# A change to a kernel

A Trainium2 kernel in raw Bass. Each change is traced through the code before it is run; then its result is given, and at the end why.

## The inputs

From the reference program:

~~~python
kernel_name = 'mk_macaron_d1_jaxref_r8_33ad34'
_drawn_inputs = setup_inputs
def setup_inputs(seed: int=0):
    np.random.seed(seed)
    _w = jnp.asarray
    def _L0_attn_setup():
        import jax, jax.numpy as jnp
        import numpy as np
        D_MODEL = 256
        NUM_HEADS = 16
        HEAD_DIM = D_MODEL // NUM_HEADS
        SCALE = HEAD_DIM ** (-0.5)
        ALPHA = 1.0
        key = jax.random.key(seed)
        ks = jax.random.split(key, 9)
        B, T = (2, 256)
        s = 0.02
        w = lambda k: jax.random.normal(k, (D_MODEL, D_MODEL), jnp.float32) * s
        b = lambda k: jax.random.normal(k, (D_MODEL,), jnp.float32) * s
        return {'x': jax.random.normal(ks[0], (B, T, D_MODEL), jnp.float32), 'q_w': w(ks[1]), 'q_b': b(ks[2]), 'k_w': w(ks[3]), 'k_b': b(ks[4]), 'v_w': w(ks[5]), 'v_b': b(ks[6]), 'o_w': w(ks[7]), 'o_b': b(ks[8])}
    _L0_attn_in = _L0_attn_setup()
    def _L0_ffn_setup():
        import jax, jax.numpy as jnp
        import numpy as np
        TOPK = 2
        NORM_TOPK = True
        SCALE = 1.0
        EPS = 1e-09
        key = jax.random.key(seed)
        ks = jax.random.split(key, 9)
        h, i, E = (256, 128, 16)
        std = 0.02
        return {'x': jax.random.normal(ks[0], (1, 256, h), jnp.float32), 'Wr': jax.random.normal(ks[1], (E, h), jnp.float32) * std, 'bias': jnp.zeros((E,), jnp.float32), 'Wg': jax.random.normal(ks[2], (E, h, i), jnp.float32) * std, 'Wu': jax.random.normal(ks[3], (E, h, i), jnp.float32) * std, 'Wd': jax.random.normal(ks[4], (E, i, h), jnp.float32) * std, 'sWg': jax.random.normal(ks[5], (h, i), jnp.float32) * std, 'sWu': jax.random.normal(ks[6], (h, i), jnp.float32) * std, 'sWd': jax.random.normal(ks[7], (i, h), jnp.float32) * std}
    _L0_ffn_in = _L0_ffn_setup()
    _d = {'L0_attn_x': _L0_attn_in['x'], 'L0_attn_q_w': _L0_attn_in['q_w'], 'L0_attn_q_b': _L0_attn_in['q_b'], 'L0_attn_k_w': _L0_attn_in['k_w'], 'L0_attn_k_b': _L0_attn_in['k_b'], 'L0_attn_v_w': _L0_attn_in['v_w'], 'L0_attn_v_b': _L0_attn_in['v_b'], 'L0_attn_o_w': _L0_attn_in['o_w'], 'L0_attn_o_b': _L0_attn_in['o_b'], 'L0_ffn_Wr': _L0_ffn_in['Wr'], 'L0_ffn_bias': _L0_ffn_in['bias'], 'L0_ffn_Wg': _L0_ffn_in['Wg'], 'L0_ffn_Wu': _L0_ffn_in['Wu'], 'L0_ffn_Wd': _L0_ffn_in['Wd'], 'L0_ffn_sWg': _L0_ffn_in['sWg'], 'L0_ffn_sWu': _L0_ffn_in['sWu'], 'L0_ffn_sWd': _L0_ffn_in['sWd']}
    _x0 = _d['L0_attn_x']
    _d['L0_attn_x'] = jax.random.normal(jax.random.fold_in(jax.random.key(seed), 1), (2, 512, 256), dtype=_x0.dtype)
    del _x0
    return _d
def setup_inputs(seed=0):
    import zlib
    import numpy as np
    out = dict(_drawn_inputs(seed))
    spreads = {'L0_ffn_bias': (0.0, 0.8)}
    factors = {'L0_attn_q_w': 8.0,
     'L0_attn_q_b': 64.0,
     'L0_attn_k_w': 8.0,
     'L0_attn_k_b': 22.548,
     'L0_attn_v_b': 8.0,
     'L0_attn_o_b': 2.954,
     'L0_ffn_Wr': 7.39,
     'L0_ffn_Wg': 6.784,
     'L0_ffn_Wu': 6.694,
     'L0_ffn_Wd': 6.69,
     'L0_ffn_sWg': 4.845,
     'L0_ffn_sWu': 4.753,
     'L0_ffn_sWd': 4.769}
    for name, (base, spread) in spreads.items():
        noise = np.random.default_rng([zlib.crc32(name.encode()), seed]).standard_normal(out[name].shape)
        drawn = base * np.exp(spread * noise) if base else spread * noise
        out[name] = jnp.asarray(drawn.astype(out[name].dtype))
    for name, factor in factors.items():
        out[name] = (out[name] * factor).astype(out[name].dtype)
    return out
~~~

## The kernel

This version passes the check below. Parts that the changes do not touch are left out, as marked.

~~~python
from contextlib import ExitStack
import concourse.bass as bass
from concourse import mybir
ALU = mybir.AluOpType
ACT = mybir.ActivationFunctionType
AX = mybir.AxisListType
F32 = mybir.dt.float32
F32R = mybir.dt.float32r
BF16 = mybir.dt.bfloat16
F16 = mybir.dt.float16
I32 = mybir.dt.int32
# ... lines 12 to 18 stand in the diff
    N = B * SEQ
    NT = N // P
    KT = D // P
    NP_ = NT // 2
    H, HD = 16, 16
    QT = SEQ // P
    NB = (2 * N + E * (P - 1)) // P
    G = 4
    NG = B * H // G
    RING = 4
# ... lines 29 to 32 left out
    XW = D + 1
    NOWHERE = 1 << 29
    STK = 6 * HD
    STM = STK + 2
    STD = STM + 3
    VW = HD + 1
    assert (P, KT, F, NB, QT) == (128, 2, 128, 31, 4)
# ... lines 40 to 46 stand in the diff
        def sb(name, shape, dt=F32, to=ctx):
            return to.enter_context(nc.sbuf_tensor(name, shape, dt))
        def sem(name):
            return ctx.enter_context(nc.semaphore(name))
        bank = [ctx.enter_context(nc.psum_tensor(f"bank{i}", [P, 512], F32)) for i in range(8)]
        wh = sb("wh", [P, E + 1, WE], F32R)
        r0 = ExitStack()
        w_raw = sb("w_raw", [P, E + 1, WE], F32, r0)
        r0.close()
        wl = sb("wl", [P, E + 1, WE], F32R)
        rw = [sb(f"rw_{i}", [P, KT, E], F32R) for i in "hl"]
        rw_s = sb("rw_s", [P, KT, E])
        res = sb("res", [P, NT, D])
# ... lines 60 to 67 left out
        mv = sb("mv", [P, NT, 2])
        rstd = sb("rstd", [P, NT])
        dev = sb("dev", [P, NT])
        warm = sb("warm", [P, 1])
# ... lines 72 to 77 stand in the diff
        ob = sb("ob", [P, D])
        rb = sb("rb", [P, E])
        dn = sb("dn", [P, E])
# ... lines 81 to 87 left out
        gate = sb("gate", [P, 2, NT])
        nblk = sb("nblk", [P, E])
        base = sb("base", [P, E])
# ... lines 91 to 94 left out
        r1 = ExitStack()
        xnT = [sb(f"xnT_{i}", [P, KT, N], F32R, r1) for i in "hl"]
        r1.close()
        r1 = ExitStack()
        sb("below_wa", [P, 2 * KT * N], F32, r1)
        r0 = ExitStack()
        wa_raw = [sb(f"wa_raw{j}", [P, KT, D], F32, r0) for j in "qkv"]
        r0.close()
        wa_l = [sb(f"wa{j}_l", [P, KT, D], F32R, r1) for j in "qkv"]
        wa = [[sb(f"wa{j}_h", [P, KT, D], F32R, r1), wa_l[j]] for j in range(3)]
        r1.close()
        ct = [sb(f"ct{i}", [P, 1280]) for i in range(6)]
        r2 = ExitStack()
        yg = [sb(f"yg{i}", [P, 2, D], F32, r2) for i in range(4)]
        xb = [sb(f"xb{i}", [P, XW], F32, r2) for i in range(RING)]
        yi = [sb(f"yi{i}", [P, 1], U32, r2) for i in range(2 * RING)]
        xT = [[sb(f"xT{j}_{i}", [P, KT, P], F32R, r2) for i in "hl"] for j in range(2)]
        sg = [sb(f"sg{i}", [P, F], F32, r2) for i in range(2)]
        hm = [sb(f"hm{i}", [P, F], F32, r2) for i in range(2)]
        hT = [[sb(f"hT{j}_{i}", [P, P], F32R, r2) for i in "hl"] for j in range(2)]
        ysb = [sb(f"ysb{i}", [P, D], F32, r2) for i in range(RING)]
        zeros = sb("zeros", [P, XW], F32, r2)
        lgT = sb("lgT", [E, N], F32, r2)
        lg = sb("lg", [P, NT, E], F32, r2)
        pr = sb("pr", [P, NT, E], F32, r2)
        tmp = sb("tmp", [P, NT, E], F32, r2)
        oh = sb("oh", [P, 2, NT, E], F32, r2)
# ... lines 122 to 128 stand in the diff
        r3 = ExitStack()
        pq = [sb(f"pq{i}", [P, 512], F32, r3) for i in range(2)]
        part = [sb(f"part{j}", [P, 3, SEQ], BF16, r3) for j in range(3)]
        for t in (0, NT // 2):
            part.append(xn[:, t:t + 4, :].rearrange("p t d -> p (t d)")[:, 0:3 * SEQ // 2].bitcast(BF16)
                        .rearrange("p (i t) -> p i t", i=3))
        r3.close()
        r3 = ExitStack()
        junk = [sb(f"junk{i}", [P, 512], BF16, r3) for i in range(3)]
        negm = [sb(f"negm{i}", [P, 2, G * QT], BF16, r3) for i in range(2)]
        mmax = [sb(f"mmax{i}", [P, G * QT], F32, r3) for i in range(2)]
        mT = [sb(f"mT{i}", [2 * G * QT, P], BF16, r3) for i in range(2)]
        rc = sb("rc", [P, QT, G], F32, r3)
        osb = [sb(f"osb{i}", [P, 512], F32, r3) for i in range(2)]
        wo_h = sb("wo_h", [P, KT, D], F32R, r3)
        r0 = ExitStack()
        wo_raw = sb("wo_raw", [P, KT, D], F32, r0)
        r0.close()
        wo = [wo_h, sb("wo_l", [P, KT, D], F32R, r3)]
        r3.close()
        sb("below_v", [P, 3584], F32)
        V = sb("V", [P, NT, H * VW + 16])
        s_x = [sem(f"s_x{r}") for r in range(NP_)]
        s_small = sem("s_small")
        s_const = sem("s_const")
# ... lines 154 to 157 left out
        s_rw = sem("s_rw")
# ... lines 159 to 189 left out
        s_ysh = sem("s_ysh")
        s_ye = sem("s_ye")
# ... lines 192 to 203 stand in the diff
        s_qk = sem("s_qk")
        s_ph = sem("s_ph")
        s_pr = sem("s_pr")
        s_pm = sem("s_pm")
# ... lines 208 to 225 left out
        s_wo = sem("s_wo")
        s_o = sem("s_o")
# ... lines 228 to 234 stand in the diff
        off = [512, 1024, 896]
        LEAD = 6
# ... lines 237 to 239 left out
        def three(eng, to, xs, ws, ins):
            terms = [(k, a, b) for k in range(KT) for a, b in ((0, 0), (0, 1), (1, 0))] if ins is None else ins
            for i, (k, a, b) in enumerate(terms):
                mm = eng.matmul(to, xs(k, a), ws(k, b), start=i == 0, stop=i == len(terms) - 1)
# ... lines 244 to 251 left out
        def _(sp):
            def load_x(r):
                sp.dma_start(res[:, 2 * r:2 * r + 2, :], x_v[:, 2 * r:2 * r + 2, :]).then_inc(s_x[r], 16)
            def load_expert(q):
                sp.dma_start(w_raw[:, order[q], :], experts[order[q]]).then_inc(s_w[q], 16)
            for r in range(NP_):
                load_x(r)
            sp.dma_start(rw_s[:], r_w).then_inc(s_small, 16)
            sp.dma_start(rb[:], r_b.partition_broadcast(P)).then_inc(s_small, 16)
# ... lines 261 to 268 stand in the diff
                load_expert(q)
            sp.wait_ge(s_zero, 3)
            sp.dma_start(slots_x.rearrange("(p a) d -> p a d", p=P),
                         zeros[:, None, :].to_broadcast([P, NB, XW])).then_inc(s_fill, 16)
            for q in range(6, E + 1):
                load_expert(q)
            def blocks(f):
                def load(q, r):
                    sp.dma_start(xb[r][:], slots_x[bass.ds((q * RING + r) * P, P), :]).then_inc(s_xb[r], 16)
                def step(q, r):
                    sp.wait_ge(s_xt, q * RING + (r + f * NB + 1))
                    sp.wait_ge(s_yi, q * RING + (r + f * NB + 1))
                    load(q + 1, r)
                for i in range(4):
                    sp.wait_ge(s_sc[i], 16 * NT // 2 * (f + 1))
                for b in range(RING):
                    load(0, b)
                with sp.Fori(0, NB // RING - 1) as n:
# ... lines 287 to 290 left out
            def load_results(f):
                for r in range(RING):
                    sp.wait_ge(s_ys[r], 16 * ((NB - r + RING - 1) // RING) * (f + 1))
                rows_v = results.rearrange("(f k t p) d -> f t p k d", f=2, k=2, p=P)
                for t in range(NT):
                    if t >= 4:
                        sp.wait_ge(s_cmb, NT * f + t - 3)
                    sp.dma_start(yg[t % 4][:], rows_v[f, t]).then_inc(s_yg[t % 4], 16)
            def attention():
                def store_parts(it):
                    sp.wait_ge(s_pl, it + 1)
                    c, m, op = it // 4, it // 2 % 2, it % 2
                    sp.dma_start(parts_d[op, m, c].rearrange("i p t -> p i t"), part[it % 5][:])\
                        .then_inc(s_pd[it], 16)
                def load_stacks(g):
                    c, hg = g // 4, g % 4
                    for it in (4 * c + hg // 2 * 2, 4 * c + hg // 2 * 2 + 1):
                        sp.wait_ge(s_pd[it], 16)
                    if g >= 3:
                        sp.wait_ge(s_st, 3 * G * (g - 2))
                    for op, stk in ((1, stk_k), (0, stk_q)):
                        row = 0
                        for a, n in ((0, 3), (1, 2), (2, 1)):
                            src = parts_d[op, hg // 2, c].rearrange("i (d h) t -> d i h t", d=HD)
                            src = src[:, :, hg % 2 * G:(hg % 2 + 1) * G, :].rearrange("d i h t -> d i (h t)")
                            src = src[:, a:a + 1, :].to_broadcast([HD, n, G * SEQ]) if op else src[:, 0:n, :]
                            dst = stk[g % 3][row:row + n * HD, :, :].rearrange("p h t -> p (h t)")
# ... lines 318 to 326 stand in the diff
                    sp.dma_start(dst, mT[g % 2][:]).then_inc(s_mr[g % 2], 16)
                for it in (0, 1):
                    store_parts(it)
                load_stacks(0)
# ... lines 331 to 337 stand in the diff
                    store_parts(it)
                load_stacks(2)
# ... lines 340 to 350 left out
            for t in range(NT):
                sp.wait_ge(s_cmb, NT + t + 1)
                sp.dma_start(out_v[:, t, :], res[:, t, :]).then_inc(s_out, 16)
            sp.wait_ge(s_out, 16 * NT)
        @block.gpsimd
        def _(pool):
            steps = [0]
            def link(ins):
                steps[0] += 1
                ins.then_inc(s_pool, 1)
                pool.wait_ge(s_pool, steps[0])
            pool.memset(eps[:], EPS_LN).then_inc(s_zero, 1)
            pool.memset(zeros[:, 0:D], 0.0).then_inc(s_zero, 1)
            pool.memset(zeros[:, D:XW].bitcast(I32), NOWHERE).then_inc(s_zero, 1)
            link(pool.memset(ident[:], 0.0))
            pool.affine_select(out=ident[:], in_=ident[:], compare_op=ALU.not_equal, fill=1.0, base=0,
                               pattern=[[-1, P]], channel_multiplier=1).then_inc(s_const, 1)
# ... lines 368 to 374 left out
            link(pool.affine_select(out=lt[:], in_=lt[:], compare_op=ALU.is_gt, fill=0.0, base=0,
                                    pattern=[[1, E], [-1, E]], channel_multiplier=0))
            link(pool.memset(ones_b[:], 1.0))
            link(pool.affine_select(out=below_b[:], in_=ones_b[:], compare_op=ALU.is_gt, fill=0.0, base=0,
                                    pattern=[[1, P]], channel_multiplier=-1))
            pool.tensor_copy(ident_b[:], ident[:]).then_inc(s_const, 1)
# ... lines 381 to 386 left out
            def scatter(f):
                for k in range(2):
                    for half in range(2):
# ... lines 390 to 392 left out
                        elif half == 0:
                            pool.wait_ge(s_xn, NP_ * (2 * f + 1))
# ... lines 395 to 400 left out
                        for t in tiles:
                            where = bass.IndirectOffsetOnAxis(ap=slot[:, k, t:t + 1], axis=0)
                            pool.indirect_dma_start(slots_x, where, xn[:, t, :], None)\
                                .then_inc(s_sc[2 * k + half], 16)
            def scatter_results(f):
                def step(b, live):
# ... lines 407 to 409 left out
                    if live[3]:
                        c = b - 3
                        pool.wait_ge(s_ye, f * NB + c + 1)
                        pool.wait_ge(s_yi, f * NB + c + 1)
                        where = bass.IndirectOffsetOnAxis(ap=yi[c % (2 * RING)][:], axis=0)
# ... lines 415 to 448 stand in the diff
            scatter_results(0)
            for it in range(8):
                if it == 3:
                    pool.wait_ge(s_xn, 2 * NP_)
                    pool.wait_ge(s_pl, it)
                    for i in range(3):
                        pool.memset(stk_q[i][STK:STM + 1, :, :], 1.0).then_inc(s_ones, 1)
                    pool.wait_ge(s_ones, 3)
                pool.wait_ge(s_pm, it + 1)
                pool.tensor_tensor(part[it % 5][:, 2, :], pq[it % 2][:], part[it % 5][:, 1, :], ALU.subtract)\
                    .then_inc(s_pl, 1)
            for t in range(NT):
                pool.tensor_tensor(res[:, t, :], res[:, t, :], ob[:], ALU.add).then_inc(s_resb, 1)
            for it in range(3, 8):
                pool.wait_ge(s_pd[it], 16)
            raw = wo_raw[:]
            pool.dma_start(raw, o_w).then_inc(s_wos, 16)
            pool.wait_ge(s_wos, 16)
            link(pool.tensor_copy(wo[0][:], raw))
            pool.tensor_tensor(wo[1][:], raw, wo[0][:].bitcast(F32), ALU.subtract).then_inc(s_wo, 1)
# ... lines 469 to 471 left out
        def _(act):
            def load_table(func):
                act.activation(warm[:], eps[:], func)
            def split_high(q):
                act.wait_ge(s_w[q], 16)
                act.activation(wh[:, order[q], :], w_raw[:, order[q], :], ACT.Copy).then_inc(s_whi, 1)
            def deviation(n, r):
                act.wait_ge(s_mv, NP_ * n + r + 1)
                act.activation(dev[:, 2 * r:2 * r + 2], mv[:, 2 * r:2 * r + 2, 1], ACT.Sqrt, bias=eps[:])\
                    .then_inc(s_dev, 1)
            def turn_high(n, r):
                act.wait_ge(s_tr, NP_ * n + r + 1)
                src = bank[r % 2][:].rearrange("p (k t) -> p k t", k=KT)
                act.activation(xnT[0][:, :, 2 * P * r:2 * P * (r + 1)], src, ACT.Copy).then_inc(s_thi, 1)
            def norm_turns(n, turn):
# ... lines 487 to 494 stand in the diff
                    act.wait_ge(s_hm, j - 1)
                act.activation(sg[par][:], bank[2 + par][:, 0:F], ACT.Silu).then_inc(s_sg, 1)
            def hidden_high(j, par, first):
# ... lines 498 to 500 left out
                act.activation(hT[par][0][:], bank[4 + par][:, 0:P], ACT.Copy).then_inc(s_hth, 1)
            def ffn(f):
                load_table(ACT.Exp)
                for i in range(2):
                    act.wait_ge(s_rt, 2 * f + i + 1)
                    act.activation(lgT[:, i * 512:(i + 1) * 512], bank[2 + i][0:E, :], ACT.Copy).then_inc(s_lt, 1)
                act.wait_ge(s_lg, f + 1)
# ... lines 508 to 520 stand in the diff
                        act.wait_ge(s_xt, f * NB + b + 1)
                        if b < 2:
                            act.wait_ge(s_gu, j - 1)
                        act.activation(xT[b % 2][0][:], bank[b % 2][:, 0:D].rearrange("p (k t) -> p k t", k=KT),
                                       ACT.Copy).then_inc(s_xth, 1)
# ... lines 526 to 528 left out
                        hidden_high(j - 2, j % 2, False)
                over_blocks(step)
# ... lines 531 to 540 stand in the diff
                act.wait_ge(s_qk, it + 1)
                if it >= 5:
                    act.wait_ge(s_pd[it - 5], 16)
                act.activation(part[it % 5][:, 0, :], bank[2 + it % 2][:], ACT.Identity, bias=qkb[:, op, m:m + 1])\
                    .then_inc(s_ph, 1)
            load_table(ACT.Sqrt)
            act.wait_ge(s_qkb, 1)
            for r in range(3):
# ... lines 549 to 562 stand in the diff
                if g >= 2:
                    act.wait_ge(s_otr, g - 1)
                if g == 0:
# ... lines 566 to 571 stand in the diff
                    if n >= 6 and i == 0:
                        act.wait_ge(s_pv, (n - 6) // G + 1)
                    act.activation(ct[n % 6][:, a:b], bank[2 + i][:, 0:b - a], ACT.Exp, bias=dec_b[:] if i else 0.0)\
                        .then_inc(s_exp, 1)
                if n % G == 2 and n > G:
                    out_of_v(n // G - 1)
            out_of_v(NG - 1)
            for r in range(NP_):
# ... lines 580 to 584 left out
        def _(pe):
            def turn(n, r):
                if r >= 2:
                    pe.wait_ge(s_tlo, NP_ * n + r - 1)
# ... lines 589 to 593 left out
            def rows(t):
# ... lines 595 to 608 left out
            def ffn(f, n):
                for r in range(NP_):
                    pe.wait_ge(s_tlo, NP_ * n + r + 1)
# ... lines 612 to 647 left out
                if f == 0:
                    pe.wait_ge(s_wlo_v, len(VEC_LOWS))
                    pe.wait_ge(s_wlo_p, len(POOL_LOWS))
                whl = [w[:].rearrange("p e n -> p (e n)") for w in (wh, wl)]
                at = {}
                def step(b, live):
# ... lines 654 to 673 left out
                    if live[3]:
                        if f or b >= 5:
                            pe.wait_ge(s_ye, n - 4)
                        down(j - 3, (j - 3) % 2, lambda c: whl[c][:, bass.ds(at[b - 3] + KT * GU, D)])
                over_blocks(step)
            pe.wait_ge(s_const, 1)
            for r in range(NP_):
                pe.wait_ge(s_xn, r + 1)
                turn(0, r)
            pe.wait_ge(s_rw, 2)
            pe.wait_ge(s_const, 2)
            ffn(0, 0)
            def v_products(c):
                for t in range(c * QT, (c + 1) * QT):
                    if t >= 2:
                        pe.wait_ge(s_v, t - 1)
                    three(pe, bank[4 + t % 2][:, 0:D], rows(t), lambda k, b: wa[2][b][:, k, :], None)\
                        .then_inc(s_vp, 1)
            def qk_product(it):
                c, m, op = it // 4, it // 2 % 2, it % 2
                if it >= 2:
                    pe.wait_ge(s_pr, it - 1)
                three(pe, bank[2 + it % 2][:], lambda k, a: wa[op][a][:, k, m * P:(m + 1) * P],
                      lambda k, b: xnT[b][:, k, c * SEQ:(c + 1) * SEQ], None).then_inc(s_qk, 1)
            for c in range(B):
                for r in (2 * c, 2 * c + 1):
# ... lines 700 to 706 stand in the diff
                for it in range(4 * c, 4 * c + 4):
                    qk_product(it)
            v_products(1)
            def score(n, i):
                g, u, num = n // G, n % G, QT * n + QT - 1 - i
                if n % G == 0 and i == QT - 1:
# ... lines 713 to 715 left out
                pe.matmul(bank[s_bank[num % 3]][:, 0:(i + 1) * P], stk_k[g % 3][0:STK, u, i * P:(i + 1) * P],
                          stk_q[g % 3][0:STK, u, 0:(i + 1) * P], start=True, stop=True).then_inc(s_s, 1)
            def scores_t(n, i):
# ... lines 719 to 723 left out
                q, k = stk_q[g % 3], stk_k[g % 3]
                if i == 0:
                    pe.matmul(bank[2][:], ident_b[:], dec_d[:, None, :].to_broadcast([P, QT, P]), start=True,
                              stop=False, skip_group_check=True)
                    for j in range(QT):
# ... lines 729 to 743 left out
            def times_v(g, j):
# ... lines 745 to 749 left out
                for behind_it in (False, True)[0:1 + (j < QT - 1)]:
                    lo, hi, at = ((j + 1) * P, SEQ, off[j]) if behind_it else (j * P, (j + 1) * P, j * P)
                    for u in range(G):
                        n, h = G * g + u, G * hg + u
                        mm = pe.matmul(bank[6][32 * u:32 * u + 32, lo:hi], V[:, c * QT + j, h * VW:h * VW + 32],
                                       ct[n % 6][:, at:at + hi - lo], start=j == 0, stop=not behind_it,
                                       skip_group_check=True)
                if j == QT - 1:
                    mm.then_inc(s_pv, 1)
            def out_turn(g):
# ... lines 760 to 763 left out
                for i in range(QT):
                    mm = pe.transpose(bank[7][:, i * P:(i + 1) * P], osb[g % 2][:, i * P:(i + 1) * P], ident[:])
# ... lines 766 to 772 stand in the diff
                    pe.wait_ge(s_ones, 3)
                    pe.wait_ge(s_dec, 96)
                for i in range(QT):
                    if 0 <= ahead < NH:
                        score(ahead, QT - 1 - i)
# ... lines 778 to 785 left out
            for r in range(NP_):
                pe.wait_ge(s_att, 4 * (r // 2 + 1))
                turn(2, r)
            pe.wait_ge(s_tlo, 3 * NP_)
            pe.wait_ge(s_wo, 1)
            for t in range(NT):
                if t >= 2:
                    pe.wait_ge(s_res2, t - 1)
                three(pe, bank[2 + t % 2][:, 0:D], rows(t), lambda k, b: wo[b][:, k, :], None).then_inc(s_o, 1)
            for r in range(NP_):
                pe.wait_ge(s_xn, 2 * NP_ + r + 1)
# ... lines 797 to 799 left out
        def _(dve):
            steps = [0]
            def link(ins):
                steps[0] += 1
                ins.then_inc(s_dv, 1)
                dve.wait_ge(s_dv, steps[0])
            def split_low(i):
# ... lines 807 to 809 left out
                dve.tensor_tensor(wl[:, e, :], w_raw[:, e, :], wh[:, e, :].bitcast(F32), ALU.subtract)\
                    .then_inc(s_wlo_v, 1)
            def statistics(r):
                for t in (2 * r, 2 * r + 1):
                    ins = dve.bn_stats(stats[:, t, :], res[:, t, :])
# ... lines 815 to 818 left out
            def normal_rows(n, r):
                dve.wait_ge(s_dev, NP_ * n + r + 1)
                link(dve.reciprocal(rstd[:, 2 * r:2 * r + 2], dev[:, 2 * r:2 * r + 2]))
                for t in (2 * r, 2 * r + 1):
                    ins = dve.tensor_scalar(xn[:, t, 0:D], res[:, t, :], mv[:, t, 0:1], rstd[:, t:t + 1],
                                            ALU.subtract, ALU.mult)
                ins.then_inc(s_xn, 1)
            def turn_low(n, r):
                dve.wait_ge(s_thi, NP_ * n + r + 1)
# ... lines 828 to 840 stand in the diff
                return a.unsqueeze(2).to_broadcast([P, NT, E])
            def over_t(a):
                return a[:, None, :].to_broadcast([P, NT, E])
# ... lines 844 to 850 stand in the diff
                link(red(mx[:], lg[:], AX.X, ALU.max))
                tt(lg[:], lg[:], over_e(mx[:]), ALU.subtract).then_inc(s_lg, 1)
                dve.wait_ge(s_ex, f + 1)
                link(red(mx[:], pr[:], AX.X, ALU.add))
                link(dve.reciprocal(rsum[:], mx[:]))
                link(tt(pr[:], pr[:], over_e(rsum[:]), ALU.mult))
                for k in range(2):
                    src = pr
                    if k:
                        link(dve.scalar_tensor_tensor(out=lg[:].rearrange("p t e -> p (t e)"),
                                                      in0=oh[:, 0].rearrange("p t e -> p (t e)"), scalar=-4.0,
                                                      in1=pr[:].rearrange("p t e -> p (t e)"), op0=ALU.mult,
                                                      op1=ALU.add))
# ... lines 864 to 866 left out
                    link(tt(tmp[:], tmp[:], over_t(dn[:]), ALU.mult))
                    link(red(fst[:], tmp[:], AX.X, ALU.max))
                    link(tt(oh[:, k], over_t(dn[:]), over_e(fst[:]), ALU.is_equal))
                tt(ohs[:], oh[:, 0], oh[:, 1], ALU.add).then_inc(s_oh, 1)
                link(tt(fst[:], top[:, 0, :], top[:, 1, :], ALU.add))
                link(dve.tensor_scalar(fst[:], fst[:], EPS_TOP, None, ALU.add))
# ... lines 873 to 896 left out
                dve.tensor_scalar(bexi[:, 0:NB], bex[:], float(WE), None, ALU.mult).then_inc(s_slot, 1)
            def hidden(j, par):
                dve.wait_ge(s_sg, j + 1)
            def times_up(j, par, first):
# ... lines 901 to 903 left out
                dve.tensor_tensor(hm[par][:], sg[par][:], bank[2 + par][:, F:GU], ALU.mult).then_inc(s_hm, 1)
            def hidden_low(j, par):
                dve.wait_ge(s_hth, j + 1)
                dve.tensor_tensor(hT[par][1][:], bank[4 + par][:, 0:P], hT[par][0][:].bitcast(F32), ALU.subtract)\
                    .then_inc(s_htl, 1)
            def ffn(f):
                route(f)
                for i in range(NT + 3):
# ... lines 912 to 916 left out
                    if 0 <= i - 3 < NT:
                        dve.wait_ge(s_y, j - 2)
                        dve.scalar_tensor_tensor(out=res[:, i - 3, :], in0=bank[6 + (j - 3) % 2][:, 0:D], scalar=0.5,
# ... lines 920 to 925 stand in the diff
                        dve.wait_ge(s_xth, f * NB + b + 1)
                        dve.tensor_tensor(xT[b % 2][1][:], bank[b % 2][:, 0:D].rearrange("p (k t) -> p k t", k=KT),
                                          xT[b % 2][0][:].bitcast(F32), ALU.subtract).then_inc(s_xtl, 1)
# ... lines 929 to 932 left out
                    if live[3]:
                        r = (b - 3) % RING
                        dve.wait_ge(s_y, j - 2)
                        if f or b - 3 >= RING:
                            dve.wait_ge(s_ys[r], 16 * ((NB - r + RING - 1) // RING * f + (b - 3) // RING))
# ... lines 938 to 952 stand in the diff
            def part_rest(it):
                m, op = it // 2 % 2, it % 2
                dve.wait_ge(s_ph, it + 1)
                if it >= 2:
                    dve.wait_ge(s_pl, it - 1)
# ... lines 958 to 993 stand in the diff
            part_rest(3)
            turn_low(1, 2)
            turn_low(1, 3)
            dve.wait_ge(s_vone, 1)
# ... lines 998 to 1001 left out
            def maximum(n, i):
                g, num = n // G, QT * n + QT - 1 - i
                dve.wait_ge(s_s, num + 1)
                w = (i + 1) * P
                dve.tensor_tensor_reduce(junk[num % 3][:, 0:w], bank[s_bank[num % 3]][:, 0:w], dec[:, 512 - w:512], 1.0, NEG,
                                         ALU.add, ALU.max, mmax[g % 2][:, n % G * QT + i:n % G * QT + i + 1])\
                    .then_inc(s_max, 1)
            def normalise(g):
# ... lines 1010 to 1014 left out
                src = bank[7][:].rearrange("p (i u w) -> p i u w", i=QT, w=32)
                link(dve.reciprocal(rc[:], src[:, :, :, HD]))
                to = att[:, c * QT:(c + 1) * QT, hg * G * HD:(hg + 1) * G * HD].rearrange("p i (u w) -> p i u w", w=HD)
                dve.tensor_tensor(to, src[:, :, :, 0:HD], rc[:].unsqueeze(3).to_broadcast([P, QT, G, HD]), ALU.mult)\
                    .then_inc(s_att, 1)
            def maxima_out(n):
                if n % G == 0 and G <= n <= NH:
                    g = n // G - 1
                    dve.wait_ge(s_mt, g + 1)
                    if g >= 2:
# ... lines 1025 to 1031 stand in the diff
                    for i in range(QT):
                        if i == 2:
                            maxima_out(ahead)
                        maximum(ahead, QT - 1 - i)
                else:
                    maxima_out(ahead)
                if ahead % G == G - 1 and ahead < NH:
# ... lines 1039 to 1041 left out
                    dve.wait_ge(s_max, QT * (ahead + 1))
                    link(dve.tensor_scalar(negm[g % 2][:, 0, :], mmax[g % 2][:], -1.0, None, ALU.mult))
                    dve.scalar_tensor_tensor(out=negm[g % 2][:, 1, :], in0=mmax[g % 2][:], scalar=-1.0,
                                             in1=negm[g % 2][:, 0, :], op0=ALU.mult, op1=ALU.subtract)\
# ... lines 1046 to 1048 left out
            for r in range(NP_):
                turn_low(2, r)
            dve.wait_ge(s_resb, NT)
            def projected(r):
                for t in (2 * r, 2 * r + 1):
                    dve.wait_ge(s_o, t + 1)
                    dve.tensor_tensor(res[:, t, :], bank[2 + t % 2][:, 0:D], res[:, t, :], ALU.add)\
                        .then_inc(s_res2, 1)
# ... lines 1057 to 1067 stand in the diff
def kernel(**inputs):
    import numpy as np
    import concourse.bacc as bacc
    from concourse.bass_utils import run_bass_kernel_spmd
    a = {name.removeprefix("L0_"): np.asarray(v) for name, v in inputs.items()}
    given = {"x": a["attn_x"], "v_b": a["attn_v_b"], "o_b": a["attn_o_b"], "r_b": a["ffn_bias"]}
    for i in "qkvo":
        given[f"{i}_w"] = _by_partition(a[f"attn_{i}_w"].T)
    given["q_w"], given["k_w"] = (_heads_inside(given[f"{i}_w"]) for i in "qk")
    given["r_w"] = _by_partition(a["ffn_Wr"].T)
    given["qk_b"] = np.stack([_heads_inside(a[f"attn_{i}_b"]).reshape(-1, P) for i in "qk"]).transpose(2, 0, 1)
    g, u, d = (np.concatenate([a[f"ffn_W{i}"], a[f"ffn_sW{i}"][None]]) for i in "gud")
    n = len(g)
# ... lines 1081 to 1086 stand in the diff
        arrays[f"in_{name}"] = v = np.ascontiguousarray(given[name])
        args.append(nc.dram_tensor(f"in_{name}", v.shape, mybir.dt.from_np(v.dtype), kind="ExternalInput").ap())
    args.append(nc.dram_tensor("out", given["x"].shape, F32, kind="ExternalOutput").ap())
    macaron_kernel(nc, *args)
    r = run_bass_kernel_spmd(nc, [arrays], core_ids=[0])
    return r.results[0]["out"]
~~~

## The check

Each version is built for the chip and then run in the instruction-level simulator with its race detector on. The run must end, and the outputs must be finite and agree with the reference within bounds. A version can fail by a data race, a semaphore race, a deadlock, NaN or inf, wrong values, a read of memory that it has not written, or a refusal by the build. The simulator fills memory that was never written with NaN and refuses most reads of bytes that still belong to an earlier tile.

## Change 1, to the kernel above

~~~diff
--- before.py
+++ after.py
@@ -12,7 +12,7 @@
 U32 = mybir.dt.uint32
 P = 128
 NEG = -3.0e38
-def macaron_kernel(nc, x, q_w, k_w, v_w, o_w, qk_b, v_b, o_b, r_w, r_b, experts, out):
+def macaron_kernel(nc, x, q_w, k_w, v_w, o_w, qk_b, v_b, o_b, r_w, r_b, experts, masks, out):
     B, SEQ, D = x.shape
     E = experts.shape[0] - 1
     F = experts.shape[2] // 6
@@ -40,7 +40,6 @@
     x_v = x.rearrange("b (t p) d -> p (b t) d", p=P)
     out_v = out.rearrange("b (t p) d -> p (b t) d", p=P)
     slots_x = nc.dram_tensor("slots_x", (NB * P, XW), F32, kind="Internal").ap()
-    rows_d = nc.dram_tensor("rows_d", (5, SEQ), BF16, kind="Internal").ap()
     results = nc.dram_tensor("results", (2 * 2 * N, D), F32, kind="Internal").ap()
     parts_d = nc.dram_tensor("parts_d", (2, KT, B, 3, P, SEQ), BF16, kind="Internal").ap()
     with ExitStack() as ctx:
@@ -72,6 +71,8 @@
         eps = sb("eps", [P, 1])
         dec = sb("dec", [P, 512])
         dec_d = sb("dec_d", [P, P], BF16)
+        rows_k = sb("rows_k", [3, SEQ], BF16)
+        rows_q = sb("rows_q", [2, SEQ], BF16)
         dec_b = sb("dec_b", [P, 1])
         qkb = sb("qkb", [P, 2, KT])
         vb = sb("vb", [P, D])
@@ -122,7 +123,7 @@
         ohs = sb("ohs", [P, NT, E], BF16, r2)
         big = sb("big", [P, NB * E], F32, r2)
         iota_i = sb("iota_i", [P, 512], I32, r2)
-        rows = sb("rows", [1, 5, SEQ], BF16, r2)
+        masks_s = sb("masks_s", [P, P + SEQ], F32, r2)
         r2.close()
         stk_k = [sb(f"stk_k{i}", [STD, G, SEQ], BF16) for i in range(3)]
         stk_q = [sb(f"stk_q{i}", [STD, G, SEQ], BF16) for i in range(3)]
@@ -192,12 +193,15 @@
         s_yi = sem("s_yi")
         s_ys = [sem(f"s_ys{i}") for i in range(RING)]
         s_yg = [sem(f"s_yg{i}") for i in range(4)]
+        s_cm0 = sem("s_cm0")
         s_cmb = sem("s_cmb")
         s_was = [sem(f"s_was{i}") for i in range(3)]
+        s_wah = sem("s_wah")
         s_wap = sem("s_wap")
         s_qkb = sem("s_qkb")
         s_vone = sem("s_vone")
         s_ones = sem("s_ones")
+        s_msk = sem("s_msk")
         s_row = sem("s_row")
         s_dec = sem("s_dec")
         s_resb = sem("s_resb")
@@ -228,7 +232,7 @@
         s_res2 = sem("s_res2")
         s_out = sem("s_out")
         order = [E] + list(range(E))
-        POOL_LOWS = range(2, 8)
+        POOL_LOWS = range(2, 11)
         VEC_LOWS = [q for q in range(E + 1) if q not in POOL_LOWS]
         NJ = NT + NB
         behind = {0: (3, 0), 2: (3, 384), 1: (4, 0)}
@@ -261,8 +265,13 @@
             sp.dma_start(qkb[:], qk_b).then_inc(s_small, 16)
             sp.dma_start(vb[:], v_b.partition_broadcast(P)).then_inc(s_small, 16)
             sp.dma_start(ob[:], o_b.partition_broadcast(P)).then_inc(s_small, 16)
+            sp.dma_start(masks_s[:, 0:P], masks[:, SEQ:SEQ + P]).then_inc(s_msk, 16)
+            sp.dma_start(masks_s[0:3, P:P + SEQ], masks[0:3, SEQ + P:2 * SEQ + P]).then_inc(s_msk, 16)
+            sp.dma_start(masks_s[32:34, P:P + SEQ], masks[3:5, SEQ + P:2 * SEQ + P]).then_inc(s_msk, 16)
             for q in range(3):
                 load_expert(q)
+            sp.dma_start(dec[:], masks[:, 0:SEQ]).then_inc(s_msk, 16)
+            sp.dma_start(dec_b[:], masks[:, 2 * SEQ + P:2 * SEQ + P + 1]).then_inc(s_msk, 16)
             for j, w in enumerate((q_w, k_w, v_w)):
                 sp.dma_start(wa_raw[j][:], w).then_inc(s_was[j], 16)
             for q in range(3, 6):
@@ -318,9 +327,9 @@
                             sp.dma_start(dst, src).then_inc(s_stk[g % 3], 16)
                             row += n * HD
                 def decay_rows(i):
-                    dup = rows_d[:, None, :].to_broadcast([5, G, SEQ])
-                    sp.dma_start(stk_k[i][STM:STD, :, :], dup[0:3]).then_inc(s_dec, 16)
-                    sp.dma_start(stk_q[i][STM + 1:STD, :, :], dup[3:5]).then_inc(s_dec, 16)
+                    for to, own in ((stk_k[i][STM:STD, :, :], rows_k), (stk_q[i][STM + 1:STD, :, :], rows_q)):
+                        n = own.shape[0]
+                        sp.dma_start(to, own[:, None, :].to_broadcast([n, G, SEQ])).then_inc(s_dec, 16)
                 def store_maxima(g):
                     sp.wait_ge(s_mts, g + 1)
                     dst = stk_k[g % 3][STK:STM, :, :].rearrange("a u (i t) -> a (u i) t", t=P)
@@ -331,7 +340,7 @@
                 for it in (2, 3, 4):
                     store_parts(it)
                 load_stacks(1)
-                sp.wait_ge(s_row, 16)
+                sp.wait_ge(s_row, 3)
                 for i in range(3):
                     decay_rows(i)
                 for it in (5, 6, 7):
@@ -415,34 +424,9 @@
                         pool.indirect_dma_start(results, where, ysb[c % RING][:], None, bounds_check=4 * N - 1,
                                                 oob_is_err=False).then_inc(s_ys[c % RING], 16)
                 over_blocks(step)
-            link(pool.iota(iota_i[:], pattern=[[1, 512]], base=-384, channel_multiplier=-1))
-            link(pool.tensor_copy(dec[:], iota_i[:]))
-            link(pool.affine_select(out=dec[:], in_=dec[:], compare_op=ALU.is_ge, fill=NEG, base=384,
-                                    pattern=[[-1, 512]], channel_multiplier=1))
-            link(pool.iota(iota_i[:, 0:P], pattern=[[-1, P]], base=0, channel_multiplier=1))
-            link(pool.tensor_copy(dec_d[:], iota_i[:, 0:P]))
-            link(pool.affine_select(out=dec_d[:], in_=dec_d[:], compare_op=ALU.is_ge, fill=NEG, base=0,
-                                    pattern=[[1, P]], channel_multiplier=-1))
-            link(pool.iota(iota_i[:, 0:1], pattern=[[1, 1]], base=1 - P, channel_multiplier=1))
-            pool.tensor_copy(dec_b[:], iota_i[:, 0:1]).then_inc(s_const, 1)
-            link(pool.memset(rows[:], 0.0))
-            for k, lo, hi, value in ((1, 2, 3, -P), (1, 3, 4, -2 * P), (2, 3, 4, -P), (3, 0, 1, 1), (4, 1, 2, 1)):
-                link(pool.memset(rows[:, k, lo * P:hi * P], float(value)))
-            link(pool.iota(iota_i[0:1, :], pattern=[[0, QT], [-1, P]], base=-1, channel_multiplier=0))
-            link(pool.tensor_copy(rows[:, 0, :], iota_i[0:1, :]))
-            pool.dma_start(rows_d[None, :, :], rows[:]).then_inc(s_row, 16)
+            pool.memset(V[:], 1.0).then_inc(s_vone, 1)
             pool.wait_ge(s_small, 80)
             pool.tensor_scalar(qkb[:, 0, :], qkb[:, 0, :], HD ** -0.5, None, ALU.mult).then_inc(s_qkb, 1)
-            for j in range(3):
-                raw = wa_raw[j][:]
-                pool.wait_ge(s_was[j], 16)
-                if j == 0:
-                    link(pool.tensor_scalar(raw, raw, HD ** -0.5, None, ALU.mult))
-                link(pool.tensor_copy(wa[j][0][:], raw))
-                link(pool.tensor_tensor(wa[j][1][:], raw, wa[j][0][:].bitcast(F32), ALU.subtract))
-            pool.nop().then_inc(s_wap, 1)
-            pool.wait_ge(s_row, 16)
-            pool.memset(V[:], 1.0).then_inc(s_vone, 1)
             for q in POOL_LOWS:
                 split_low(q)
             scatter(0)
@@ -487,8 +471,13 @@
                 for r in range(NP_ + 2):
                     if r < NP_:
                         deviation(n, r)
+                    if r == 2 and n == 0:
+                        act.wait_ge(s_small, 80)
+                        act.activation(rw[0][:], rw_s[:], ACT.Copy).then_inc(s_rw, 1)
                     if r >= 2:
                         turn_high(turn, r - 2)
+                        if n == 0:
+                            split_high(r - 2)
             def hidden(j, par, first):
                 act.wait_ge(s_gu, j + 1)
                 if not first:
@@ -508,13 +497,18 @@
                 act.activation(pr[:], lg[:], ACT.Exp).then_inc(s_ex, 1)
                 load_table(ACT.Silu)
                 if f == 0:
-                    for q in range(2, E + 1):
+                    for q in range(NP_, E + 1):
                         split_high(q)
                 for i in range(NT + 2):
                     if i < NT:
                         hidden(f * NJ + i, (f * NJ + i) % 2, i < 2 and not f)
                     if 0 <= i - 1 < NT:
                         hidden_high(f * NJ + i - 1, (f * NJ + i - 1) % 2, i - 1 < 2 and not f)
+                if f == 0:
+                    for j in range(3):
+                        act.wait_ge(s_was[j], 16)
+                        act.activation(wa[j][0][:], wa_raw[j][:], ACT.Copy, scale=1.0 if j else HD ** -0.5)\
+                            .then_inc(s_wah, 1)
                 def step(b, live):
                     j = f * NJ + NT + b
                     if live[0]:
@@ -531,10 +525,10 @@
             act.wait_ge(s_zero, 2)
             load_table(ACT.Sqrt)
             norm_turns(0, 0)
-            act.wait_ge(s_small, 80)
-            act.activation(rw[0][:], rw_s[:], ACT.Copy).then_inc(s_rw, 1)
-            for q in range(2):
-                split_high(q)
+            act.wait_ge(s_msk, 80)
+            act.activation(dec_d[:], masks_s[:, 0:P], ACT.Copy).then_inc(s_row, 1)
+            act.activation(rows_k[:], masks_s[0:3, P:P + SEQ], ACT.Copy).then_inc(s_row, 1)
+            act.activation(rows_q[:], masks_s[32:34, P:P + SEQ], ACT.Copy).then_inc(s_row, 1)
             ffn(0)
             def part_high(it):
                 m, op = it // 2 % 2, it % 2
@@ -549,14 +543,24 @@
                 deviation(1, r)
                 if r < 2:
                     turn_high(1, r)
-            for it in range(3):
+            def part_middle(it):
+                act.wait_ge(s_pr, it + 1)
+                act.activation(part[it % 5][:, 1, :], pq[it % 2][:], ACT.Copy).then_inc(s_pm, 1)
+            part_high(0)
+            for it in (1, 2):
                 part_high(it)
+                part_middle(it - 1)
             deviation(1, 3)
             part_high(3)
+            part_middle(2)
             for r in (2, 3):
                 turn_high(1, r)
-            for it in range(4, 8):
+            part_middle(3)
+            part_high(4)
+            for it in range(5, 8):
                 part_high(it)
+                part_middle(it - 1)
+            part_middle(7)
             load_table(ACT.Exp)
             def out_of_v(g):
                 act.wait_ge(s_pv, g + 1)
@@ -566,6 +570,7 @@
                     for it in range(3, 8):
                         act.wait_ge(s_pd[it], 16)
                 act.activation(osb[g % 2][:], bank[6][:], ACT.Copy).then_inc(s_ot, 1)
+            act.wait_ge(s_msk, 80)
             for n in range(NH):
                 for i, (a, b) in enumerate(((0, 512), (512, 1024), (1024, 1280))):
                     act.wait_ge(s_st, 3 * n + i + 1)
@@ -700,7 +705,7 @@
                     pe.wait_ge(s_xn, NP_ + r + 1)
                     turn(1, r)
                 if c == 0:
-                    pe.wait_ge(s_wap, 1)
+                    pe.wait_ge(s_wap, 3)
                 else:
                     v_products(0)
                 pe.wait_ge(s_tlo, NP_ + 2 * c + 2)
@@ -766,7 +771,7 @@
                 mm.then_inc(s_otr, 1)
             pe.wait_ge(s_pr, 8)
             pe.wait_ge(s_v, NT)
-            pe.wait_ge(s_const, 3)
+            pe.wait_ge(s_row, 1)
             for n in range(-LEAD, NH + G):
                 ahead = n + LEAD
                 if n == 0:
@@ -828,13 +833,15 @@
                 src = bank[r % 2][:].rearrange("p (k t) -> p k t", k=KT)
                 at = (slice(None), slice(None), slice(2 * P * r, 2 * P * (r + 1)))
                 dve.tensor_tensor(xnT[1][at], src, xnT[0][at].bitcast(F32), ALU.subtract).then_inc(s_tlo, 1)
-            def norm(n, turn, ready):
+            def norm(n, turn, ready, then=None):
                 for r in range(NP_ + 2):
                     if r < NP_:
                         ready(r)
                         statistics(r)
                     if 1 <= r <= NP_:
                         normal_rows(n, r - 1)
+                    if r == NP_ and then:
+                        then()
                     if r >= 2:
                         turn_low(turn, r - 2)
             def over_e(a):
@@ -844,7 +851,6 @@
             def route(f):
                 dve.wait_ge(s_lr, f + 1)
                 if f == 0:
-                    dve.wait_ge(s_small, 80)
                     dve.wait_ge(s_const, 2)
                 tt, red = dve.tensor_tensor, dve.tensor_reduce
                 link(tt(lg[:], bank[6][:, 0:NT * E].rearrange("p (t e) -> p t e", e=E), over_t(rb[:]), ALU.add))
@@ -920,6 +926,12 @@
                                                  in1=res[:, i - 3, :], op0=ALU.mult, op1=ALU.add).then_inc(s_ysh, 1)
                     if f == 0 and i + 2 < len(VEC_LOWS):
                         split_low(i + 2)
+                if f == 0:
+                    for j in range(3):
+                        dve.wait_ge(s_wah, j + 1)
+                        dve.scalar_tensor_tensor(out=wa[j][1][:], in0=wa_raw[j][:], scalar=1.0 if j else HD ** -0.5,
+                                                 in1=wa[j][0][:].bitcast(F32), op0=ALU.mult, op1=ALU.subtract)\
+                            .then_inc(s_wap, 1)
                 def step(b, live):
                     j = f * NJ + NT + b
                     if live[0]:
@@ -938,15 +950,23 @@
                         dve.tensor_copy(ysb[r][:], bank[6 + (j - 3) % 2][:, 0:D]).then_inc(s_ye, 1)
                 over_blocks(step)
                 dve.wait_ge(s_ysh, NT * (f + 1))
-            def combine(f, t):
-                dve.wait_ge(s_yg[t % 4], 16 * (2 * f + t // 4 + 1))
-                link(dve.scalar_tensor_tensor(out=res[:, t, :], in0=yg[t % 4][:, 0, :], scalar=gate[:, 0, t:t + 1],
-                                              in1=res[:, t, :], op0=ALU.mult, op1=ALU.add))
-                dve.scalar_tensor_tensor(out=res[:, t, :], in0=yg[t % 4][:, 1, :], scalar=gate[:, 1, t:t + 1],
-                                         in1=res[:, t, :], op0=ALU.mult, op1=ALU.add).then_inc(s_cmb, 1)
-            norm(0, 0, lambda r: dve.wait_ge(s_x[r], 16))
-            dve.wait_ge(s_rw, 1)
-            dve.tensor_tensor(rw[1][:], rw_s[:], rw[0][:].bitcast(F32), ALU.subtract).then_inc(s_rw, 1)
+            def combine(f, r):
+                for k in range(2):
+                    for t in (2 * r, 2 * r + 1):
+                        if k == 0:
+                            dve.wait_ge(s_yg[t % 4], 16 * (2 * f + t // 4 + 1))
+                        else:
+                            dve.wait_ge(s_cm0, NT * f + t + 1)
+                        dve.scalar_tensor_tensor(out=res[:, t, :], in0=yg[t % 4][:, k, :],
+                                                 scalar=gate[:, k, t:t + 1], in1=res[:, t, :], op0=ALU.mult,
+                                                 op1=ALU.add).then_inc((s_cm0, s_cmb)[k], 1)
+            def loaded(r):
+                dve.wait_ge(s_x[r], 16)
+            def router_low():
+                dve.wait_ge(s_small, 80)
+                dve.wait_ge(s_rw, 1)
+                dve.tensor_tensor(rw[1][:], rw_s[:], rw[0][:].bitcast(F32), ALU.subtract).then_inc(s_rw, 1)
+            norm(0, 0, loaded, router_low)
             for i in range(2):
                 split_low(i)
             ffn(0)
@@ -958,36 +978,30 @@
                 dve.scalar_tensor_tensor(out=pq[it % 2][:], in0=bank[2 + it % 2][:], scalar=qkb[:, op, m:m + 1],
                                          in1=part[it % 5][:, 0, :], op0=ALU.add, op1=ALU.subtract)\
                     .then_inc(s_pr, 1)
-                dve.wait_ge(s_pr, it + 1)
-                dve.tensor_copy(part[it % 5][:, 1, :], pq[it % 2][:]).then_inc(s_pm, 1)
             def v_rows(c):
                 for t in range(c * QT, (c + 1) * QT):
                     dve.wait_ge(s_vp, t + 1)
                     to = V[:, t, 0:H * VW].rearrange("p (h w) -> p h w", w=VW)[:, :, 0:HD]
                     dve.tensor_tensor(to, bank[4 + t % 2][:, 0:D].rearrange("p (h w) -> p h w", w=HD),
                                       vb[:].rearrange("p (h w) -> p h w", w=HD), ALU.add).then_inc(s_v, 1)
-            for t in (0, 1):
-                combine(0, t)
+            combine(0, 0)
             dve.wait_ge(s_cmb, 2)
             statistics(0)
-            combine(0, 2)
+            combine(0, 1)
             normal_rows(1, 0)
-            turn_low(1, 0)
-            combine(0, 3)
             dve.wait_ge(s_cmb, 4)
             statistics(1)
+            turn_low(1, 0)
             normal_rows(1, 1)
-            combine(0, 4)
+            combine(0, 2)
             turn_low(1, 1)
-            combine(0, 5)
             dve.wait_ge(s_cmb, 6)
             statistics(2)
             normal_rows(1, 2)
             part_rest(0)
             part_rest(1)
-            combine(0, 6)
+            combine(0, 3)
             part_rest(2)
-            combine(0, 7)
             dve.wait_ge(s_cmb, 8)
             statistics(3)
             normal_rows(1, 3)
@@ -1025,7 +1039,7 @@
                         dve.wait_ge(s_mr[g % 2], 16 * (g // 2))
                     dve.tensor_copy(mT[g % 2][:], bank[7][:].bitcast(BF16)[0:2 * G * QT, 0:P]).then_inc(s_mts, 1)
             dve.wait_ge(s_pl, 8)
-            dve.wait_ge(s_const, 3)
+            dve.wait_ge(s_msk, 80)
             for n in range(-LEAD, NH + G + 1):
                 ahead = n + LEAD
                 if 0 <= ahead < NH:
@@ -1057,11 +1071,23 @@
                 dve.wait_ge(s_res2, 2 * r + 2)
             norm(2, 3, projected)
             ffn(1)
-            for t in range(NT):
-                combine(1, t)
-_INS = ["x", "q_w", "k_w", "v_w", "o_w", "qk_b", "v_b", "o_b", "r_w", "r_b", "experts"]
+            for r in range(NP_):
+                combine(1, r)
+_INS = ["x", "q_w", "k_w", "v_w", "o_w", "qk_b", "v_b", "o_b", "r_w", "r_b", "experts", "masks"]
 def _by_partition(a):
     return a.reshape(-1, P, a.shape[1]).transpose(1, 0, 2)
+def _masks():
+    import numpy as np
+    p, c = np.arange(P)[:, None], np.arange(512)[None]
+    behind = np.where(c - 384 <= p, c - 384.0 - p, NEG)
+    diagonal = np.where(p <= c[:, :P], p - 1.0 * c[:, :P], NEG)
+    rows = np.zeros((P, 512))
+    tile = c[0] // P
+    rows[0] = -(c[0] % P + 1)
+    rows[1] = -P * np.maximum(tile - 1, 0)
+    rows[2] = -P * (tile == 3)
+    rows[3], rows[4] = tile == 0, tile == 1
+    return np.concatenate([behind, diagonal, rows, p - 127.0], axis=1).astype(np.float32)
 def _heads_inside(a):
     b = a.reshape(a.shape[:-1] + (-1, 8, 16))
     return b.swapaxes(-1, -2).reshape(a.shape)
@@ -1081,6 +1107,7 @@
     gu = np.stack([w.reshape(n, -1, P, w.shape[2]) for w in (g, u)], axis=3)
     gu = gu.transpose(0, 2, 1, 3, 4).reshape(n, P, -1)
     given["experts"] = np.concatenate([gu, d], axis=2)
+    given["masks"] = _masks()
     nc = bacc.Bacc("TRN2", target_bir_lowering=False, num_devices=1)
     arrays, args = {}, []
     for name in _INS:
~~~

### Trace

1. Hunks in order.
- Signature and `_INS`: new DRAM input `masks`. `rows_d` is dropped.
- New SBUF tiles `rows_k` [3,512] and `rows_q` [2,512], BF16.
- In the `r2` stack, `rows` [1,5,SEQ] BF16 becomes `masks_s` [P, P+SEQ] F32.
- New semaphores `s_cm0`, `s_wah`, `s_msk`.
- `POOL_LOWS` grows to 2..10.
- SP: five mask DMAs on `s_msk`. `decay_rows` now reads SBUF, and `s_row` is awaited at 3.
- Pool: the iota block, the `rows` block, the weight split and the `s_row` wait go. `pool.memset(V[:], 1.0)` moves up.
- ACT: the `rw` high part and four `split_high` calls move into `norm_turns`. `wa` high copies, three mask copies and `part_middle` are added.
- PE: `s_wap` is awaited at 3, and `s_row` replaces `s_const` 3.
- DVE: `router_low`, the `wa` low parts, paired `combine`; the middle copy is removed; an `s_msk` wait is added.
- Host: `_masks` is added.

2. Host columns. `_masks` concatenates 512 + 128 + 512 + 1 = 1153 columns. `masks[:, SEQ:SEQ+P]` is 512:640, the diagonal. `SEQ+P:2*SEQ+P` is 640:1152, the rows. `2*SEQ+P` is 1152, the bias column. The values match the deleted code: row 0 is -(c%128+1), row 1 is 0, 0, -128, -256, row 2 is -128 in tile 3 only. This closes.

3. Weight split. ACT writes `wa[j][0]` from `wa_raw[j]` and raises `s_wah` to j+1. DVE waits `s_wah` at `j + 1` and writes `wa[j][1]`, which lies on `wa_raw[j]` because `r0.close()` precedes `wa_l`. ACT has finished reading raw j by then, and DVE's own access is element by element over identical bytes. Three increments meet `pe.wait_ge(s_wap, 3)`. In bytes from the start of `xnT`, `wa` lies at 16384..28672, beyond the 16384 bytes of `xnT`. This closes.

4. Expert splits. `r - 2` runs over 0..3 for r = 2..5, then `range(NP_, E + 1)` covers 4..16: all 17, in order. `VEC_LOWS` has 17 - 9 = 8 members. Two are done before `ffn(0)` and six at i = 0..5. Counts are taken from `len(...)`. This closes.

5. Can the new `part_middle` order deadlock? ACT runs high 0, high 1, middle 0, high 2, middle 1, deviation, high 3, middle 2, turns, middle 3, high 4. `part_rest(2)` needs `s_pl` 1, hence `s_pm` 1, hence middle 0, which needs only `part_rest(0)`. `part_rest(3)` needs `s_pl` 2, hence middle 1, which ACT issues before the turns. Middle 3 needs `part_rest(3)`, and DVE runs that before `turn_low(1, 2)`, so no cycle forms. Pool reads `part[...][:, 1, :]` after `s_pm`. This closes.

6. `combine(f, r)`. For k=0, t=2r and 2r+1 raise `s_cm0`; for k=1 each waits `NT*f+t+1`. At f=0, r=0 the values are 1 and 2; at f=1, r=3 they are 15 and 16. Increments come from DVE in order. `s_cmb` still counts one per tile. This closes.

7. Mask readers. `act.wait_ge(s_msk, 80)` equals 5 × 16, the full sum, so every part has landed. `rows_q` comes from partitions 32:34, with one input. `dec` is awaited by DVE and `dec_b` by ACT at 80, and PE gets `dec_d` through `s_row`. The three mask copies raise `s_row` to 3 before SP's wait. The readers close; the lifetime of the bytes of `masks_s` is still open.

8. Which tiles share those bytes? Offsets are taken from the start of `r2`, straight after `ct`. `yg` takes 4×2048 = 8192; `xb` 4×1028 = 4112, to 12304; `yi` 8×4, to 12336; `xT` 4×1024, to 16432; `sg` and `hm` 2×1024, to 18480; `hT` 4×512, to 20528; `ysb` 4×1024, to 24624; `zeros` 1028, to 25652; `lgT` 4096, to 29748; `lg`, `pr`, `tmp` 1536, to 31284; `oh` 1024, to 32308; `ohs` 256, to 32564; `big` 1984, to 34548; `iota_i` 2048, to 36596. So `masks_s` holds 36596..39156. Alignment padding would only move it up.

9. After `r2.close()` the same start is reused. `stk_k` takes 3×4096 = 12288 and `stk_q` 12288, to 24576. Each `r3` set is closed, then `below_v` takes 3584×4 = 14336, to 38912. `V` holds 8×288×4 = 9216 bytes: 38912..48128. `V` and `masks_s` share at least 38912..39156, or 244 bytes. Those are the last 61 F32 columns of `masks_s`, inside `P:P+SEQ`. The old `rows` held 36596..41716 and overlapped too, which explains the removed `pool.wait_ge(s_row, 16)` ahead of the memset.

10. Does anything now order `pool.memset(V[:], 1.0)` against `masks_s`? SP writes `masks_s[0:3, P:P+SEQ]` and `masks_s[32:34, P:P+SEQ]`, and ACT reads both after `act.wait_ge(s_msk, 80)`. The memset writes all 128 partitions. Before it Pool prints `eps`, `zeros`, `ident` and other constant setup, linked only to itself by `s_pool`. Its wait on `s_small` comes after the memset and would not cover `s_msk` anyway. The lines left out there are unchanged, so they cannot wait on the new `s_msk`, and `s_row` used to be raised only by Pool after this point. SP does not wait for `s_vone` before the mask DMAs in the printed lines either. The Trainium skill's page The Big Picture states that engines run in parallel and synchronise only through semaphores, so the pair is unordered.

11. Consequence in data. If the DMA lands after the memset, `V[0:3, 0, :]` and `V[32:34, 0, :]` lose ones in at least columns 16, 33 and 50 of tile 0, which `v_rows` never rewrites; those are the softmax denominators. If the memset lands after the DMA but before ACT's copy, decay rows become 1.0. ACT's read also conflicts with the memset.

12. Other overlaps. `masks_s` also lies under `part[2]` (34816..37888), but ACT writes that first, long after its own mask copies and much later waits. `rows_k` and `rows_q` stand outside the stacks, so they outlive `r2`. No further fault appears.

13. Forecast. The one fault found is the early memset of `V` over the tail of `masks_s`, against two DMA writes and two ACT reads with no semaphore between them. The missing order holds on every schedule, so the race detector should report it before any wrong value is compared.

Verdict before the run: it fails with a data race (chance of passing: 5 in 100).

### Result

The version was refused by the build.

~~~text
ValueError: Your last dimension for in_masks ap.ap=[[1153, 128]] isn't contiguous! This results in O(n) DMAs for 1 element each. Fix or silence with `dma_start(..., allow_slow_non_contiguous=True)` or `with nc.allow_non_contiguous_dma(reason=...)`, which add [1, 1] padding
  line 1117, in kernel: macaron_kernel(nc, *args)
  line 255, in macaron_kernel: @block.sync
  line 274, in _: sp.dma_start(dec_b[:], masks[:, 2 * SEQ + P:2 * SEQ + P + 1]).then_inc(s_msk, 16)
~~~

## Trying a fix

The message refuses the load of dec_b at its line 274. The slice `masks[:, 2 * SEQ + P:2 * SEQ + P + 1]` is column 1152 of 1153, so ap=[[1153, 128]] has 128 single elements, 1153 apart, and no contiguous last dimension. The change set this off by moving dec_b from Pool's iota to a DMA. A repair must join the bias to a wider row: swapping `rows` and `behind` in `_masks` puts bias beside `behind`, so one 513-column load fills `dec`, and `dec_b` is its last column. Silencing would only hide the slow transfer. Four loads make 64, so three waits change. The other mask slices have contiguous rows. Steps 8 to 10 find another fault, V's memset over `masks_s`; waiting `s_row` at 3 cures it.

~~~diff
--- before.py
+++ after.py
@@ -70,9 +70,9 @@
         warm = sb("warm", [P, 1])
         eps = sb("eps", [P, 1])
-        dec = sb("dec", [P, 512])
+        dec = sb("dec", [P, SEQ + 1])
         dec_d = sb("dec_d", [P, P], BF16)
         rows_k = sb("rows_k", [3, SEQ], BF16)
         rows_q = sb("rows_q", [2, SEQ], BF16)
-        dec_b = sb("dec_b", [P, 1])
+        dec_b = dec[:, SEQ:SEQ + 1]
         qkb = sb("qkb", [P, 2, KT])
         vb = sb("vb", [P, D])
@@ -267,10 +267,9 @@
             sp.dma_start(ob[:], o_b.partition_broadcast(P)).then_inc(s_small, 16)
             sp.dma_start(masks_s[:, 0:P], masks[:, SEQ:SEQ + P]).then_inc(s_msk, 16)
-            sp.dma_start(masks_s[0:3, P:P + SEQ], masks[0:3, SEQ + P:2 * SEQ + P]).then_inc(s_msk, 16)
-            sp.dma_start(masks_s[32:34, P:P + SEQ], masks[3:5, SEQ + P:2 * SEQ + P]).then_inc(s_msk, 16)
+            sp.dma_start(masks_s[0:3, P:P + SEQ], masks[0:3, 0:SEQ]).then_inc(s_msk, 16)
+            sp.dma_start(masks_s[32:34, P:P + SEQ], masks[3:5, 0:SEQ]).then_inc(s_msk, 16)
             for q in range(3):
                 load_expert(q)
-            sp.dma_start(dec[:], masks[:, 0:SEQ]).then_inc(s_msk, 16)
-            sp.dma_start(dec_b[:], masks[:, 2 * SEQ + P:2 * SEQ + P + 1]).then_inc(s_msk, 16)
+            sp.dma_start(dec[:], masks[:, SEQ + P:2 * SEQ + P + 1]).then_inc(s_msk, 16)
             for j, w in enumerate((q_w, k_w, v_w)):
                 sp.dma_start(wa_raw[j][:], w).then_inc(s_was[j], 16)
@@ -425,4 +424,5 @@
                                                 oob_is_err=False).then_inc(s_ys[c % RING], 16)
                 over_blocks(step)
+            pool.wait_ge(s_row, 3)
             pool.memset(V[:], 1.0).then_inc(s_vone, 1)
             pool.wait_ge(s_small, 80)
@@ -526,5 +526,5 @@
             load_table(ACT.Sqrt)
             norm_turns(0, 0)
-            act.wait_ge(s_msk, 80)
+            act.wait_ge(s_msk, 64)
             act.activation(dec_d[:], masks_s[:, 0:P], ACT.Copy).then_inc(s_row, 1)
             act.activation(rows_k[:], masks_s[0:3, P:P + SEQ], ACT.Copy).then_inc(s_row, 1)
@@ -571,5 +571,5 @@
                         act.wait_ge(s_pd[it], 16)
                 act.activation(osb[g % 2][:], bank[6][:], ACT.Copy).then_inc(s_ot, 1)
-            act.wait_ge(s_msk, 80)
+            act.wait_ge(s_msk, 64)
             for n in range(NH):
                 for i, (a, b) in enumerate(((0, 512), (512, 1024), (1024, 1280))):
@@ -1040,5 +1040,5 @@
                     dve.tensor_copy(mT[g % 2][:], bank[7][:].bitcast(BF16)[0:2 * G * QT, 0:P]).then_inc(s_mts, 1)
             dve.wait_ge(s_pl, 8)
-            dve.wait_ge(s_msk, 80)
+            dve.wait_ge(s_msk, 64)
             for n in range(-LEAD, NH + G + 1):
                 ahead = n + LEAD
@@ -1088,5 +1088,5 @@
     rows[2] = -P * (tile == 3)
     rows[3], rows[4] = tile == 0, tile == 1
-    return np.concatenate([behind, diagonal, rows, p - 127.0], axis=1).astype(np.float32)
+    return np.concatenate([rows, diagonal, behind, p - 127.0], axis=1).astype(np.float32)
 def _heads_inside(a):
     b = a.reshape(a.shape[:-1] + (-1, 8, 16))
~~~

Every mask slice now has a contiguous last dimension, and the diagonal keeps columns 512:640. `dec` grows by one column where `dec_b` had its own tile, so the space total stays. The wait on `s_row` orders the memset of V after all three mask copies; ACT reaches them without Pool's later work, so no cycle is seen. The risks are another overlap among left-out lines and a build rule that the first refusal hid. Chance of passing: 82 in 100.

The patched version passed the check.

The run confirms that the wider `dec` load is accepted and that the patched version passes; it was not run on a chip. The patch cures the refusal. A repair did not have to join the bias to a wider row: keeping Pool's `iota` and `tensor_copy` for `dec_b` would have added no column load. The added wait on `s_row`, which no run tested alone, orders V's memset after the mask copies. It gives up the memset's independence of ACT; storage for `masks_s` clear of `V` would keep it.

## Why change 1 failed

The rule comes from the message: in a raw Bass kernel like this one, the builder raises `ValueError` for a DMA whose last dimension is not contiguous, unless the call or a `with nc.allow_non_contiguous_dma(...)` block explicitly allows it. The Trainium skill's DMA page supports the cost side: a non-contiguous last dimension lowers to one descriptor per element. Before the change `dec_b` was made on the chip by Pool's `iota` and `tensor_copy`, so no DMA had to fetch a column.

On a chip. The build refuses this version, so no program exists and nothing reaches a chip.

The trace in hindsight. Step 2 missed the fault, though its columns and values are right. It worked out that "`2*SEQ+P` is 1152, the bias column" and closed on the values, without asking what access pattern a one-column slice of a 1153-wide DRAM tensor gives the DMA. The slice, the row width and the 128 partitions were all printed, and the DMA page warns about a strided last dimension. That the builder refuses such a pattern unless it is explicitly allowed is the builder's own rule, known here from the message. Read as covering the whole change, step 12's "No further fault appears" is false for the same reason.

Step 13 and the verdict forecast a data race, which was the wrong failure. The build stopped first, so the overlap of steps 8 to 10 was never run without the added wait. The printed declarations still support it: `masks_s` at 36596..39156 and `V` from 38912 share at least 244 bytes, counted without padding, and no printed wait held the memset back. The patched version keeps the shared bytes and orders their uses: Pool waits for `s_row` at 3, which ACT reaches after its mask copies.

To carry over. When a change adds a DMA to a raw Bass kernel, write out the step and count pairs of its access pattern: if the last dimension is not contiguous, as with a single column of a wider DRAM tensor, this builder refuses it there unless it is explicitly allowed.
